# A change to a kernel

A Trainium2 kernel in Tile for eight cores. Each change is traced through the code before it is run; then its result is given, and at the end why.

## The reference

~~~python
import numpy as np
import jax
import jax.numpy as jnp
def _softmax(x, axis=-1):
    return jax.nn.softmax(x, axis=axis)
def _gelu(x):
    return jax.nn.gelu(x, approximate=True)
def _silu(x):
    return jax.nn.silu(x)
def _sigmoid(x):
    return jax.nn.sigmoid(x)
def _layernorm(x, axis=-1, eps=1e-05):
    m = jnp.mean(x, axis=axis, keepdims=True)
    v = jnp.var(x, axis=axis, keepdims=True)
    return (x - m) / jnp.sqrt(v + eps)
def _scatter_add(tgt, idx, src, axis=0):
    return tgt.at[idx].add(src)
def _segment_sum(src, seg, n):
    return jax.ops.segment_sum(src, seg, n)
kernel_name = 'mk_adaln_ffn_d1_seqx_r4_936328'
def setup_float32(seed: int=0):
    np.random.seed(seed)
    _w = jnp.asarray
    def _rec_inputs():
        import jax
        import jax.numpy as jnp
        _rk = jax.random.key(0)
        x = -1.394e-06 + 0.9999 * jax.random.normal(jax.random.fold_in(_rk, 1), (16, 256, 512), jnp.float32)
        _lenS = 256 - jax.random.randint(jax.random.fold_in(_rk, 7), (16,), 0, max(1, 256 // 4) + 1, jnp.int32)
        _lenS2 = 256 - jax.random.randint(jax.random.fold_in(_rk, 8), (16,), 0, max(1, 256 // 4) + 1, jnp.int32)
        cond_2048 = -0.00499425 + 1.0058 * jax.random.normal(jax.random.fold_in(_rk, 11), (16, 512), jnp.float32)
        return (x, cond_2048)
    x, cond_2048 = _rec_inputs()
    def _L0_cond_setup():
        import jax, jax.numpy as jnp
        import numpy as np
        B, T, D = (16, 128, 512)
        key = jax.random.key(0)
        k0, k1, k2, k3 = jax.random.split(key, 4)
        scale = 1.0 / np.sqrt(D)
        return {'initial_state': jax.random.normal(k0, (B, D), jnp.float32), 'inputs': jax.random.normal(k1, (B, T, D), jnp.float32), 'W_ih': jax.random.normal(k2, (D, 3 * D), jnp.float32) * scale, 'W_hh': jax.random.normal(k3, (D, 3 * D), jnp.float32) * scale, 'b_ih': jnp.zeros((3 * D,), jnp.float32), 'b_hh': jnp.zeros((3 * D,), jnp.float32)}
    _L0_cond_all = _L0_cond_setup()
    _L0_cond_in = {k: v for k, v in _L0_cond_all.items() if k in ('W_ih', 'W_hh', 'b_ih', 'b_hh')}
    del _L0_cond_all
    def _L0_ffn_setup():
        import jax, jax.numpy as jnp
        import numpy as np
        TOP_K = 2
        key = jax.random.key(0)
        ks = jax.random.split(key, 5)
        B, T, D, E, H = (4, 512, 512, 8, 352)
        s = 1.0 / np.sqrt(D)
        sh = 1.0 / np.sqrt(H)
        return {'x': jax.random.normal(ks[0], (B, T, D), dtype=jnp.float32), 'Wg': jax.random.normal(ks[1], (E, D), dtype=jnp.float32) * s, 'W1': jax.random.normal(ks[2], (E, H, D), dtype=jnp.float32) * s, 'W2': jax.random.normal(ks[3], (E, H, D), dtype=jnp.float32) * s, 'W3': jax.random.normal(ks[4], (E, D, H), dtype=jnp.float32) * sh}
    _L0_ffn_all = _L0_ffn_setup()
    _L0_ffn_in = {k: v for k, v in _L0_ffn_all.items() if k in ('Wg', 'W1', 'W2', 'W3')}
    del _L0_ffn_all
    return {'x': x, 'cond_2048': cond_2048, 'L0_cond_W_ih': _L0_cond_in['W_ih'], 'L0_cond_W_hh': _L0_cond_in['W_hh'], 'L0_cond_b_ih': _L0_cond_in['b_ih'], 'L0_cond_b_hh': _L0_cond_in['b_hh'], 'L0_ffn_Wg': _L0_ffn_in['Wg'], 'L0_ffn_W1': _L0_ffn_in['W1'], 'L0_ffn_W2': _L0_ffn_in['W2'], 'L0_ffn_W3': _L0_ffn_in['W3']}
def reference_float32(x, cond_2048, L0_cond_W_ih, L0_cond_W_hh, L0_cond_b_ih, L0_cond_b_hh, L0_ffn_Wg, L0_ffn_W1, L0_ffn_W2, L0_ffn_W3):
    import jax
    import jax.numpy as jnp
    def _L0_cond_ref(initial_state, inputs, W_ih, W_hh, b_ih, b_hh):
        import jax, jax.numpy as jnp
        import numpy as np
        B, T, D = (16, 128, 512)
        def cell(h, x):
            gi = x @ W_ih + b_ih
            gh = h @ W_hh + b_hh
            i_r, i_z, i_n = jnp.split(gi, 3, axis=-1)
            h_r, h_z, h_n = jnp.split(gh, 3, axis=-1)
            r = jax.nn.sigmoid(i_r + h_r)
            z = jax.nn.sigmoid(i_z + h_z)
            n = jnp.tanh(i_n + r * h_n)
            h_new = (1.0 - z) * n + z * h
            return (h_new, h_new)
        xs = jnp.swapaxes(inputs, 0, 1)
        _, hs = jax.lax.scan(cell, initial_state, xs)
        return jnp.swapaxes(hs, 0, 1)
    def _L0_ffn_ref(x, Wg, W1, W2, W3):
        import jax, jax.numpy as jnp
        import numpy as np
        TOP_K = 2
        E = Wg.shape[0]
        scores = jnp.einsum('btd,ed->bte', x, Wg)
        topk_s, topk_i = jax.lax.top_k(scores, TOP_K)
        probs = jax.nn.softmax(topk_s, axis=-1)
        onehot = (topk_i[..., None] == jnp.arange(E)).astype(x.dtype)
        w = jnp.einsum('btk,btke->bte', probs, onehot)
        y = jnp.zeros_like(x)
        for e in range(E):
            h = jax.nn.silu(jnp.einsum('btd,hd->bth', x, W1[e])) * jnp.einsum('btd,hd->bth', x, W2[e])
            y = y + w[..., e:e + 1] * jnp.einsum('bth,dh->btd', h, W3[e])
        return y
    x = x + _L0_ffn_ref(_L0_cond_ref(cond_2048, x, L0_cond_W_ih, L0_cond_W_hh, L0_cond_b_ih, L0_cond_b_hh), L0_ffn_Wg, L0_ffn_W1, L0_ffn_W2, L0_ffn_W3)
    return x
_drawn_inputs = setup_float32
def setup_float32(seed=0):
    import zlib
    import numpy as np
    out = dict(_drawn_inputs(seed))
    spreads = {'L0_cond_b_ih': (0.0, 0.1), 'L0_cond_b_hh': (0.0, 0.323)}
    factors = {'cond_2048': 3.616}
    for name, (base, spread) in spreads.items():
        noise = np.random.default_rng([zlib.crc32(name.encode()), seed]).standard_normal(out[name].shape)
        drawn = base * np.exp(spread * noise) if base else spread * noise
        out[name] = jnp.asarray(drawn.astype(out[name].dtype))
    for name, factor in factors.items():
        out[name] = (out[name] * factor).astype(out[name].dtype)
    return out
def setup_inputs():
    return {k: jnp.asarray(v).astype(jnp.bfloat16) for k, v in setup_float32(0).items()}
def reference(**inputs):
    out = reference_float32(**{k: v.astype(jnp.float32) for k, v in inputs.items()})
    return jax.tree.map(lambda v: v.astype(jnp.bfloat16), out)
~~~

## The kernel

This version passes the check below. Lines that stand in the diff are not repeated here, as marked.

~~~python
import concourse.bass as bass
import concourse.tile as tile
from concourse import mybir
from concourse.libnrt import PhysicalAddress, get_dma_mask_from_physical, logical_to_physical_core_id
from concourse.masks import make_identity
ACT = mybir.ActivationFunctionType
OP = mybir.AluOpType
F32 = mybir.dt.float32
BF = mybir.dt.bfloat16
L = 8
C = 32
# ... lines 12 to 17 stand in the diff
    ax = ("core_a", "core_b", "hbm")
    return {"x": (ax, None, None), "cond_2048": (ax, None)}
def kernel(tc: tile.TileContext, ins: dict, outs: list) -> None:
    nc = tc.nc
    x, cond = ins["x"], ins["cond_2048"]
    wih, whh = ins["L0_cond_W_ih"], ins["L0_cond_W_hh"]
    bih, bhh = ins["L0_cond_b_ih"], ins["L0_cond_b_hh"]
    wg, w1, w2, w3 = ins["L0_ffn_Wg"], ins["L0_ffn_W1"], ins["L0_ffn_W2"], ins["L0_ffn_W3"]
    out = outs[0]
    NT = 24
    with tc.sbuf_pool(name="const", bufs=1) as cp, tc.sbuf_pool(name="work", bufs=2) as wp:
        w3g = tc.sbuf_pool(name="gru", bufs=1)
        w3p = w3g.__enter__()
        w3sg = tc.sbuf_pool(name="w3s", bufs=2)
        w3s = w3sg.__enter__()
        stage = cp.tile([128, 128], BF, name="stage")
        nc.vector.memset(stage[:], 0.0)
        nc.scalar.dma_start(out=stage[0:8, :], in_=cond[:, :].rearrange("b (k p) -> (b k) p", p=128))
        nc.scalar.dma_start(out=stage[8:20, :], in_=bih[:].rearrange("(m p) -> m p", p=128))
        nc.scalar.dma_start(out=stage[20:32, :], in_=bhh[:].rearrange("(m p) -> m p", p=128))
        nc.scalar.dma_start(out=stage[32:64, :], in_=wg[:, :].rearrange("e (k p) -> (e k) p", p=128))
        xt = w3p.tile([128, 4, 512], BF, name="xt")
        xf = x[:, :, :].rearrange("b t d -> (b t) d")
        for k in range(4):
            nc.sync.dma_start_transpose(out=xt[:, k, :], in_=xf[:, k * 128:(k + 1) * 128])
        wih_s = w3p.tile([128, 4, 1536], BF, name="wih_s")
        whh_s = w3p.tile([128, 4, 1536], BF, name="whh_s")
        last = None
        for k in range(4):
            nc.scalar.dma_start(out=wih_s[:, k, :], in_=wih[k * 128:(k + 1) * 128, :])
        for k in range(4):
            last = nc.scalar.dma_start(out=whh_s[:, k, :], in_=whh[k * 128:(k + 1) * 128, :])
        def late(i):
            tc.add_manual_dep(i.ins, last.ins.name, mybir.DependencyInfo(mybir.DependencyClass.Sync, mybir.DependencyReason.DATA), reason="recurrent weights first")
        w1t = cp.tile([128, 4, 2848], BF, name="w1t")
        w2t = cp.tile([128, 4, 2848], BF, name="w2t")
        nc.gpsimd.memset(w1t[:, :, 2816:2848], 0.0)
        nc.gpsimd.memset(w2t[:, :, 2816:2848], 0.0)
        w3t = cp.tile([128, NT, 512], BF, name="w3t")
        w1f = w1[:, :, :].rearrange("e h d -> (e h) d")
        w2f = w2[:, :, :].rearrange("e h d -> (e h) d")
        w1f = w1[:, :, :].rearrange("e h d -> (e h) d")
        w2f = w2[:, :, :].rearrange("e h d -> (e h) d")
        for k in range(4):
            late(nc.sync.dma_start_transpose(out=w1t[:, k, 0:2816], in_=w1f[:, k * 128:(k + 1) * 128]))
            late(nc.sync.dma_start_transpose(out=w2t[:, k, 0:2816], in_=w2f[:, k * 128:(k + 1) * 128]))
        for k in range(4):
            t = w3s.tile([128, 8, 384], BF, name="w3n")
            nc.gpsimd.memset(t[:, :, 352:384], 0.0)
            late(nc.sync.dma_start(out=t[:, :, 0:352], in_=w3[:, k * 128:(k + 1) * 128, :].rearrange("e p h -> p e h")))
            late(nc.sync.dma_start_transpose(out=w3t[:, :, k * 128:(k + 1) * 128],
                                        in_=t[:].rearrange("p e h -> p (e h)")))
        xres = cp.tile([128, 4, 512], BF, name="xres")
        xv = x[:, :, :].rearrange("b (c l) d -> (b c) l d", l=L)
        for lo in range(2):
            late(nc.sync.dma_start(out=xres[lo * 64:(lo + 1) * 64, :, :], in_=xv[:, lo:L:2, :]))
        ident = cp.tile([128, 128], BF, name="ident")
        make_identity(nc, ident[:])
        ones = cp.tile([128, 1], BF, name="ones")
        nc.vector.memset(ones[:], 1.0)
        iota8 = cp.tile([128, 8], F32, name="iota8")
        nc.gpsimd.iota(iota8[:], pattern=[[1, 8]], base=0, channel_multiplier=0,
                       allow_small_or_imprecise_dtypes=True)
# ... lines 81 to 88 stand in the diff
        before = cp.tile([128, 128], BF, name="before")
        nc.gpsimd.affine_select(out=before[:], in_=allone[:], compare_op=OP.is_gt, fill=0.0, base=0,
                                pattern=[[1, 128]], channel_multiplier=-1)
        pcol = cp.tile([128, 8], F32, name="pcol")
        nc.gpsimd.memset(pcol[:], 1.0)
        nc.gpsimd.affine_select(out=pcol[:], in_=pcol[:], compare_op=OP.is_ge, fill=0.0, base=0,
                                pattern=[[-16, 8]], channel_multiplier=1)
        nc.gpsimd.affine_select(out=pcol[:], in_=pcol[:], compare_op=OP.is_ge, fill=0.0, base=15,
                                pattern=[[16, 8]], channel_multiplier=-1)
        mod16 = cp.tile([128, 8, 16], F32, name="mod16")
        prow = cp.tile([128, 8, 16], F32, name="prow")
        nc.gpsimd.iota(mod16[:], pattern=[[0, 8], [1, 16]], base=0, channel_multiplier=0,
                       allow_small_or_imprecise_dtypes=True)
        pmod = cp.tile([128, 1], F32, name="pmod")
        nc.gpsimd.iota(pmod[:], pattern=[[0, 1]], base=0, channel_multiplier=1,
                       allow_small_or_imprecise_dtypes=True)
        pdiv = cp.tile([128, 8], F32, name="pdiv")
        psum16 = cp.tile([128, 1], F32, name="psum16")
        nc.vector.tensor_tensor(out=pdiv[:], in0=pcol[:], in1=iota8[:], op=OP.mult)
        nc.vector.tensor_reduce(out=psum16[:], in_=pdiv[:], axis=mybir.AxisListType.X, op=OP.add)
        nc.vector.scalar_tensor_tensor(out=pmod[:], in0=psum16[:], scalar=-16.0, in1=pmod[:], op0=OP.mult, op1=OP.add)
# ... lines 110 to 126 stand in the diff
        for i in range(2):
            nc.vector.memset(hsx[i][:], 0.0)
        ha = cp.tile([128, 2, L, NC], BF, name="ha")
        hb = cp.tile([128, 2, L, NC], BF, name="hb")
        hh = [ha, hb]
        brz = cp.tile([128, 12], F32, name="brz")
        bhn = cp.tile([128, 4, NC], BF, name="bhn")
        wgt = cp.tile([128, 4, 8], BF, name="wgt")
        gi = w3p.tile([128, 12, L, NC], BF, name="gi")
        with tc.psum_pool(name="ps0", bufs=1) as ps0, tc.psum_pool(name="ps1", bufs=4) as ps1:
            stp = ps0.tile([128, 128], BF, name="stp")
            nc.tensor.transpose(stp[:], stage[:], ident[:])
            nc.vector.tensor_copy(out=brz[:], in_=stp[:, 8:20])
            nc.vector.tensor_tensor(out=brz[:, 0:8], in0=brz[:, 0:8], in1=stp[:, 20:28], op=OP.add)
            for kt in range(4):
                nc.vector.tensor_copy(out=bhn[:, kt, :], in_=stp[:, 28 + kt:29 + kt].to_broadcast([128, NC]))
            nc.vector.tensor_copy(out=wgt[:], in_=stp[:, 32:64].rearrange("p (e k) -> p k e", k=4))
            for i in range(2):
                nc.vector.tensor_copy(out=hsx[i][:, :, :, 1], in_=stp[:, 0:8].rearrange("p (b k) -> p k b", k=4))
            for m in range(12):
                g = ps1.tile([128, 512], F32, name="g")
                for k in range(4):
                    nc.tensor.matmul(g[:], lhsT=wih_s[:, k, m * 128:(m + 1) * 128], rhs=xt[:, k, :],
                                     start=(k == 0), stop=(k == 3))
                src = g[:].rearrange("p (n l) -> p l n", l=L)
                if m % 2:
                    nc.vector.tensor_scalar(out=gi[:, m], in0=src, scalar1=brz[:, m:m + 1], scalar2=None, op0=OP.add)
                else:
                    nc.scalar.activation(out=gi[:, m], in_=src, func=ACT.Identity, bias=brz[:, m:m + 1])
        def hs(k):
            return hh[k // 2][:, k % 2].rearrange("p l n -> p (l n)")
# ... lines 158 to 164 stand in the diff
        gate = {(g, X): bank[i][:, 0:2 * NC].rearrange("p (m n) -> p m n", m=2)
                for i, (g, X) in enumerate((g, X) for g in "rnz" for X in range(2))}
        def score(j):
            cols = slice(j * 128, (j + 1) * 128)
# ... lines 169 to 230 stand in the diff
                def hk(k):
                    if l == 0:
                        return prev[:, k, :, 1:33]
                    return hh[k // 2][:, k % 2, l - 1, :]
                def hold(X):
                    if l == 0:
                        return prev[:, 2 * X:2 * X + 2, :, 1:33]
                    return hh[X][:, :, l - 1, :].rearrange("p k (b c) -> p k b c", b=NB)
                def hnew(X):
                    if l < L - 1:
                        return hh[X][:, :, l, :].rearrange("p k (b c) -> p k b c", b=NB)
                    return cur[:, 2 * X:2 * X + 2, :, 2:34]
                cell(hk, hold, hnew, lambda m: gi[:, m:m + 2, l, :])
            def cell(hk, hold, hnew, gin):
                ps = gate
                def inject(gname, X):
                    m0 = {"r": 0, "z": 4, "n": 8}[gname]
                    src = bhn[:, 2 * X:2 * X + 2, :] if gname == "n" else gin(m0 + 2 * X)
                    nc.tensor.matmul(ps[gname, X], lhsT=ident[:], rhs=src, start=True, stop=False, skip_group_check=True)
                def mm(gname, X, ks):
                    m0 = {"r": 0, "z": 4, "n": 8}[gname] + 2 * X
                    for mi in range(2):
                        for k in ks:
                            nc.tensor.matmul(ps[gname, X][:, mi, :],
                                             lhsT=whh_s[:, k, (m0 + mi) * 128:(m0 + mi + 1) * 128],
                                             rhs=hk(k), start=False, stop=False, skip_group_check=True)
                KA, KB, KK = (0, 1), (2, 3), (0, 1, 2, 3)
                inject("r", 0)
                inject("n", 0)
                inject("r", 1)
                inject("z", 1)
                inject("z", 0)
                mm("r", 1, KA)
                mm("r", 0, KA)
                mm("n", 0, KA)
                mm("z", 0, KA)
                mm("r", 0, KB)
                mm("z", 0, KB)
                mm("n", 0, KB)
                mm("r", 1, KB)
                inject("n", 1)
                mm("n", 1, KA)
                mm("n", 1, KB)
                mm("z", 1, KB)
                mm("z", 1, KA)
                T = {}
                for X in range(2):
                    for nm in ("r", "z", "zc", "u", "n", "v", "w"):
                        T[nm, X] = wp.tile([128, 2, NC], BF, name=f"{nm}{X}")
                def sig(g, X, scale=1.0, dst=None):
                    nc.scalar.activation(out=T[dst or g, X][:], in_=ps[g, X], func=ACT.Sigmoid, scale=scale)
                def tanh(X):
                    nc.scalar.activation(out=T["n", X][:], in_=T["u", X][:], func=ACT.Tanh)
                def f4(a):
                    return a.rearrange("p k (b c) -> p k b c", b=NB)
                def umul(X):
                    nc.vector.tensor_tensor(out=T["u", X][:], in0=ps["n", X], in1=T["r", X][:], op=OP.mult)
                def uadd(X):
                    nc.vector.tensor_tensor(out=T["u", X][:], in0=T["u", X][:], in1=gin(8 + 2 * X), op=OP.add)
                def vmul(X):
                    nc.vector.tensor_tensor(out=f4(T["v", X][:]), in0=f4(T["z", X][:]), in1=hold(X), op=OP.mult)
                def wmul(X):
                    nc.vector.tensor_tensor(out=T["w", X][:], in0=T["zc", X][:], in1=T["n", X][:], op=OP.mult)
                def hadd(X):
                    nc.vector.tensor_tensor(out=hnew(X), in0=f4(T["v", X][:]), in1=f4(T["w", X][:]), op=OP.add)
                sig("r", 0)
                sig("r", 1)
                sig("z", 0)
                sig("z", 0, -1.0, "zc")
                umul(0)
                uadd(0)
                umul(1)
                vmul(0)
                uadd(1)
                tanh(0)
                sig("z", 1)
                sig("z", 1, -1.0, "zc")
                tanh(1)
                wmul(0)
                hadd(0)
                vmul(1)
                wmul(1)
                hadd(1)
            for p in range(PASSES):
                one_pass(hsx[(p + 1) % 2], hsx[p % 2], p == PASSES - 1)
            e0, e1 = hsx[0][:, :, :, 2:33], hsx[1][:, :, :, 2:33]
            d = wp.tile([128, 4, NB, 31], BF, name="d")
            d2 = wp.tile([128, 4, NB, 31], BF, name="d2")
            q2 = wp.tile([128, 4, NB, 31], BF, name="q2")
            chk = sm[0:1, 144:144 + 31 * NB].rearrange("p (b c) -> p b c", b=NB)
            for X in range(2):
                ks = slice(2 * X, 2 * X + 2)
                nc.vector.tensor_tensor(out=d[:, ks], in0=e1[:, ks], in1=e0[:, ks], op=OP.subtract)
                nc.vector.tensor_tensor(out=d2[:, ks], in0=d[:, ks], in1=d[:, ks], op=OP.mult)
                for k in (2 * X, 2 * X + 1):
                    nc.scalar.activation(out=q2[:, k], in_=e1[:, k], func=ACT.Square, scale=TOL ** 0.5)
            for k in range(4):
                nc.tensor.matmul(chk, lhsT=ones[:], rhs=d2[:, k], start=(k == 0), stop=False, skip_group_check=True)
                nc.tensor.matmul(chk, lhsT=neg1[:], rhs=q2[:, k], start=False, stop=(k == 3), skip_group_check=True)
            cm = wp.tile([1, 1], F32, name="cm")
# ... lines 331 to 337 stand in the diff
                with tc.For_i(0, C - PASSES, 1):
                    nc.vector.tensor_copy(out=st, in_=hsx[1][:, :, :, 1:33])
                    with tc.For_i(0, L, 1) as l:
                        cell(lambda k: st[:, k], lambda X: st[:, 2 * X:2 * X + 2], lambda X: st[:, 2 * X:2 * X + 2],
                             lambda m: gi[:, m:m + 2, bass.ds(l, 1), :].rearrange("p m l n -> p m (l n)"))
                        for X in range(2):
# ... lines 344 to 353 stand in the diff
        w3sg.__exit__(None, None, None)
        w3g.__exit__(None, None, None)
        evg = tc.sbuf_pool(name="moe", bufs=1, reuse_waits="tile")
        evp = evg.__enter__()
        wq = tc.sbuf_pool(name="moew", bufs=3, reuse_waits="tile")
        mp = wq.__enter__()
        every = [evp.tile([128, 8, 512], BF, name=f"every{j}") for j in range(4)]
        why = "a count of at most CAP tokens, at least one after the max with 1"
# ... lines 362 to 378 stand in the diff
            ov = out[:, :, :].rearrange("(r b) (c l) d -> (b c) r l d", r=8, l=L)
            def send(j):
                for arm in tc.SwitchCoreId([mybir.EngineType.Pool, mybir.EngineType.SP], n=256):
                    rank = arm.logical % 8
                    first = arm.logical - rank
                    phys = [logical_to_physical_core_id(first + r, arm.pa.node_id) for r in range(8)]
                    if rank:
                        to = PhysicalAddress.from_phys(phys[0])
                        cc.remote_dma(every[j][:, rank, :], every[j][:, 0, :], remote_sem=cc.sems[j], local_sem=None,
                                      pid=to.pnc, routing_id=to.rid,
                                      dma_engine_mask=get_dma_mask_from_physical(arm.pa.phys, phys[0]))
                    else:
                        if j == 0:
                            cc.wait_entry_barrier(synchronizes=[every[0][:]])
                        got = sum(bin(get_dma_mask_from_physical(p, phys[0])).count("1") for p in phys[1:])
                        cc.wait_inc(cc.sems[j], got, acquire=[every[j][:]])
                        for lo in range(2):
                            nc.sync.dma_start(out=ov[:, :, 2 * j + lo, :], in_=every[j][lo * 64:(lo + 1) * 64, :, :])
            hg, gs = {}, {}
            abt = [t[:].rearrange("p (w n) -> p w n", w=2) for t in bank[0:3]]
            gyt = [t[:].rearrange("p (w n) -> p w n", w=2) for t in bank[3:6]]
            turnc = [0]
            def gy():
                turnc[0] += 1
# ... lines 403 to 430 stand in the diff
                    for w, wt in enumerate((w1t, w2t)):
# ... lines 432 to 438 stand in the diff
                                         in_=ab[:, 0, :].shape_from_register(an[e]), func=ACT.Silu)
                    nc.vector.tensor_tensor(out=gs[i][:, t, :], in0=ab[:, 1, :], in1=st[:, :], op=OP.mult)
            def down(i):
                hf, e = divmod(i, 8)
                for m2 in range(2):
                    y = gy()
                    for mi in range(2):
                        m = 2 * m2 + mi
                        for t, h0 in enumerate((0, 128, 256)):
                            nc.tensor.matmul(y[:, mi, :].shape_from_register(pn[i]),
                                             lhsT=w3t[:, e * 3 + t, m * 128:(m + 1) * 128],
# ... lines 450 to 464 stand in the diff
                    for k in range(4):
                        nc.tensor.transpose(tts[j][:, c, k * 128:(k + 1) * 128], gts[j // 2][:, j % 2, c, :, k], ident[:])
            def finish(j):
                tt = tts[j]
                a0 = mp.tile([128, 512], BF, name="a0")
                a1 = mp.tile([128, 512], BF, name="a1")
                nc.scalar.activation(out=a1[:], in_=tt[:, 1, :], func=ACT.Copy, scale=pr[:, 1, j:j + 1])
                nc.vector.scalar_tensor_tensor(out=a0[:], in0=tt[:, 0, :], scalar=pr[:, 0, j:j + 1], in1=xres[:, j, :],
                                               op0=OP.mult, op1=OP.add)
# ... lines 474 to 499 stand in the diff
            turn(3, tail)
            finish(2)
            finish(3)
            ccg.__exit__(None, None, None)
        pxg.__exit__(None, None, None)
        wq.__exit__(None, None, None)
        evg.__exit__(None, None, None)
~~~

## The check

Each version is built for the chip and then run in the instruction-level simulator with its race detector on. The run must end, and the outputs must be finite and agree with the reference within bounds. A version can fail by a data race, a semaphore race, a deadlock, NaN or inf, wrong values, a read of memory that it has not written, or a refusal by the build. The simulator fills memory that was never written with NaN and refuses most reads of bytes that still belong to an earlier tile. Tile gives a tile its slot at its first write; tiles of one tag take their slots in the order in which the code first writes them, while other ready work may be reordered; a deadlock over slots is found when the kernel is built.

## Change 1, to the kernel above

~~~diff
--- before.py
+++ after.py
@@ -12,6 +12,7 @@
 NB = 2
 NC = NB * C
 PASSES = 4
+RING = 8
 CAP = 256
 TOL = 2.0 ** -14
 def input_shard_spec():
@@ -81,8 +82,14 @@
         iota8e = cp.tile([128, 8], F32, name="iota8e")
         nc.gpsimd.iota(iota8e[:], pattern=[[CAP, 8]], base=0, channel_multiplier=0,
                        allow_small_or_imprecise_dtypes=True)
-        iotac = cp.tile([128, CAP], BF, name="iotac")
-        nc.gpsimd.iota(iotac[:], pattern=[[1, CAP]], base=0, channel_multiplier=0,
+        iotac = cp.tile([128, 128], BF, name="iotac")
+        nc.gpsimd.iota(iotac[:], pattern=[[1, 128]], base=0, channel_multiplier=0,
+                       allow_small_or_imprecise_dtypes=True)
+        iota16 = cp.tile([128, 128], BF, name="iota16")
+        nc.gpsimd.iota(iota16[:], pattern=[[0, 8], [1, 16]], base=0, channel_multiplier=0,
+                       allow_small_or_imprecise_dtypes=True)
+        tok2 = cp.tile([128, 2], F32, name="tok2")
+        nc.gpsimd.iota(tok2[:], pattern=[[256, 2]], base=0, channel_multiplier=2,
                        allow_small_or_imprecise_dtypes=True)
         allone = cp.tile([128, 128], BF, name="allone")
         nc.gpsimd.memset(allone[:], 1.0)
@@ -110,17 +117,20 @@
         nc.vector.tensor_scalar(out=prow[:], in0=mod16[:], scalar1=pmod[:], scalar2=None, op0=OP.is_equal)
         neg1 = cp.tile([128, 1], BF, name="neg1")
         nc.vector.memset(neg1[:], -1.0)
-        htok = cp.tile([128, 4, 512], BF, name="htok")
-        rk = cp.tile([128, 4, 8], F32, name="rk")
+        hs4 = cp.tile([128, 512, 4], BF, name="hs4")
+        hgr = [cp.tile([128, CAP + 1, 4], BF, name=f"hg{i}") for i in range(RING)]
+        gidx = [cp.tile([128, 129], mybir.dt.uint16, name=f"gidx{i}") for i in range(2)]
+        for t in gidx:
+            nc.gpsimd.memset(t[:, 128:129], 0)
         pr = cp.tile([128, 2, 4], F32, name="pr")
         cidx = cp.tile([128, 4, 2, 8], mybir.dt.uint16, name="cidx")
-        cnt = cp.tile([1, 16], mybir.dt.int32, name="cnt")
+        cnt = cp.tile([1, 18], mybir.dt.int32, name="cnt")
         mx = cp.tile([128, 4, 8], F32, name="mx")
         ix = cp.tile([128, 4, 8], mybir.dt.uint32, name="ix")
         s_all = [cp.tile([128, CAP], BF, name=f"s{i}") for i in range(3)]
         for t in s_all:
             nc.gpsimd.memset(t[:], 0.0)
-        yv = [cp.tile([128, 8 * CAP, 4], BF, name=f"yv{i}") for i in range(2)]
+        yv = [cp.tile([128, CAP, 8, 4], BF, name=f"yv{i}") for i in range(2)]
         for t in yv:
             nc.gpsimd.memset(t[:], 0.0)
         hsx = [cp.tile([128, 4, NB, 34], BF, name=f"hsx{i}") for i in range(2)]
@@ -158,7 +168,8 @@
         pxg = tc.psum_pool(name="psx", bufs=1)
         px = pxg.__enter__()
         sm = px.tile([128, 512], F32, name="sm")
-        tht = px.tile([128, 2, 512], BF, name="tht")
+        lists = px.tile([128, 512], F32, name="lists")
+        tht = lists[:].bitcast(BF).rearrange("p (c d) -> p c d", c=2)
         bank = [px.tile([128, 512], F32, name=f"bank{i}") for i in range(6)]
         for t in bank[0:3]:
             nc.vector.memset(t[:, CAP:2 * CAP], 0.0)
@@ -169,62 +180,111 @@
             sc = sm[:, j * 8:(j + 1) * 8]
             for k in range(4):
                 nc.tensor.matmul(sc, lhsT=hs(k)[:, cols], rhs=wgt[:, k, :], start=(k == 0), stop=(k == 3), skip_group_check=True)
-            for k in range(4):
-                nc.tensor.transpose(tht[:, j % 2, k * 128:(k + 1) * 128], hs(k)[:, cols], ident[:])
-            for q in range(2):
-                nc.scalar.copy(out=htok[:, j, q * 256:(q + 1) * 256], in_=tht[:, j % 2, q * 256:(q + 1) * 256])
             scs = wp.tile([128, 8], F32, name="scs")
             nc.vector.tensor_copy(out=scs[:], in_=sc)
             nc.vector.max(out=mx[:, j, :], in_=scs[:])
             nc.vector.max_index(out=ix[:, j, :], in_max=mx[:, j, :], in_values=scs[:])
-        def route(hf):
+        def spread(j, engs):
+            for X in range(2):
+                src = hh[X][:, :, 2 * j:2 * j + 2, :].rearrange("p k l n -> p k (l n)")
+                dst = hs4[:, j * 128:(j + 1) * 128, 2 * X:2 * X + 2].rearrange("p n k -> p k n")
+                if engs[X] is nc.scalar:
+                    nc.scalar.copy(out=dst, in_=src)
+                else:
+                    engs[X].tensor_copy(out=dst, in_=src)
+        rt = {}
+        def route1(hf, ve):
             js = slice(2 * hf, 2 * hf + 2)
             ixf = wp.tile([128, 2, 2], F32, name="ixf")
-            nc.vector.tensor_copy(out=ixf[:], in_=ix[:, js, 0:2].rearrange("p j c -> p c j"))
+            ve.tensor_copy(out=ixf[:], in_=ix[:, js, 0:2].rearrange("p j c -> p c j"))
             oc = wp.tile([128, 2, 2, 8], F32, name="oc")
             nc.vector.tensor_tensor(out=oc[:].rearrange("p c j e -> p (c j) e"),
-                                    in0=ixf[:].rearrange("p c j -> p (c j)").unsqueeze(2).to_broadcast([128, 4, 8]),
-                                    in1=iota8[:].unsqueeze(1).to_broadcast([128, 4, 8]), op=OP.is_equal)
+                             in0=ixf[:].rearrange("p c j -> p (c j)").unsqueeze(2).to_broadcast([128, 4, 8]),
+                             in1=iota8[:].unsqueeze(1).to_broadcast([128, 4, 8]), op=OP.is_equal)
             oo = wp.tile([128, 2, 8], BF, name="oo")
-            nc.vector.tensor_tensor(out=oo[:], in0=oc[:, 0], in1=oc[:, 1], op=OP.add)
+            ve.tensor_tensor(out=oo[:], in0=oc[:, 0], in1=oc[:, 1], op=OP.add)
+            rt[hf] = oc, oo
+        def route2(hf, ve):
+            js = slice(2 * hf, 2 * hf + 2)
+            oc, oo = rt[hf]
             rp = sm[:, 32 + hf * 16:48 + hf * 16].rearrange("p (j e) -> p j e", e=8)
             nc.tensor.matmul(rp, lhsT=before[:], rhs=oo[:], start=True, stop=False, skip_group_check=True)
             nc.tensor.matmul(rp[:, 1, :], lhsT=allone[:], rhs=oo[:, 0, :], start=False, stop=True, skip_group_check=True)
             tot = sm[0:1, 64 + hf * 8:72 + hf * 8]
             for q in range(2):
                 nc.tensor.matmul(tot, lhsT=ones[:], rhs=oo[:, q, :], start=(q == 0), stop=(q == 1), skip_group_check=True)
-            om = wp.tile([128, 2, 8], F32, name="om")
-            nc.vector.scalar_tensor_tensor(out=om[:], in0=rp, scalar=1.0, in1=oo[:], op0=OP.add, op1=OP.mult)
-            nc.vector.tensor_scalar(out=rk[:, js, :], in0=om[:], scalar1=-1.0, scalar2=None, op0=OP.add)
-            nc.vector.tensor_scalar(out=cnt[:, hf * 8:hf * 8 + 8], in0=tot, scalar1=1.0, scalar2=None, op0=OP.max)
-            dm = wp.tile([128, 2], F32, name="dm")
-            nc.vector.tensor_tensor(out=dm[:], in0=mx[:, js, 0], in1=mx[:, js, 1], op=OP.subtract)
-            th = wp.tile([128, 2], F32, name="th")
-            nc.scalar.activation(out=th[:], in_=dm[:], func=ACT.Tanh, scale=0.5)
             at = wp.tile([128, 2, 8], F32, name="at")
             nc.vector.tensor_tensor(out=at[:], in0=rp, in1=iota8e[:].unsqueeze(1).to_broadcast([128, 2, 8]), op=OP.add)
             sl = wp.tile([128, 2, 2, 8], F32, name="sl")
             nc.vector.tensor_tensor(out=sl[:].rearrange("p c j e -> p c (j e)"), in0=oc[:].rearrange("p c j e -> p c (j e)"),
-                                    in1=at[:].rearrange("p j e -> p (j e)").unsqueeze(1).to_broadcast([128, 2, 16]), op=OP.mult)
+                             in1=at[:].rearrange("p j e -> p (j e)").unsqueeze(1).to_broadcast([128, 2, 16]), op=OP.mult)
             so = wp.tile([128, 2, 2], F32, name="so")
             nc.vector.tensor_reduce(out=so[:].rearrange("p j c -> p c j"), in_=sl[:], axis=mybir.AxisListType.X, op=OP.add)
+            sof = so[:].rearrange("p j c -> p (j c)")
+            hi0 = wp.tile([128, 4], F32, name="hi0")
+            hi = wp.tile([128, 4], F32, name="hi")
+            lo = wp.tile([128, 4], F32, name="lo")
+            nc.vector.tensor_scalar(out=hi0[:], in0=sof, scalar1=1.0 / 16, scalar2=-15.0 / 32, op0=OP.mult, op1=OP.add)
+            nc.vector.tensor_scalar(out=hi0[:], in0=hi0[:], scalar1=1.5 * 2.0 ** 23, scalar2=None, op0=OP.add)
+            nc.vector.tensor_scalar(out=hi[:], in0=hi0[:], scalar1=-1.5 * 2.0 ** 23, scalar2=None, op0=OP.add)
+            nc.vector.scalar_tensor_tensor(out=lo[:], in0=hi[:], scalar=-16.0, in1=sof, op0=OP.mult, op1=OP.add)
+            lh = wp.tile([128, 4, 128], BF, name="lh")
+            hh_ = wp.tile([128, 4, 128], BF, name="hh_")
+            for q in range(4):
+                nc.vector.tensor_scalar(out=lh[:, q, :], in0=iota16[:], scalar1=lo[:, q:q + 1], scalar2=None, op0=OP.is_equal)
+                nc.vector.tensor_scalar(out=hh_[:, q, :], in0=iotac[:], scalar1=hi[:, q:q + 1], scalar2=tok2[:, q // 2:q // 2 + 1],
+                                 op0=OP.is_equal, op1=OP.mult)
+            nc.vector.tensor_scalar(out=cnt[:, hf * 8:hf * 8 + 8], in0=tot, scalar1=1.0, scalar2=None, op0=OP.max)
+            nc.vector.tensor_reduce(out=cnt[:, 16 + hf:17 + hf], in_=cnt[:, hf * 8:hf * 8 + 8], axis=mybir.AxisListType.X, op=OP.max)
+            rt[hf] = hi, lo, so, sof, lh, hh_
+        def route3(hf, ve):
+            js = slice(2 * hf, 2 * hf + 2)
+            hi, lo, so, sof, lh, hh_ = rt[hf]
+            gl = lists[:, hf * 128:hf * 128 + 128]
+            for q in range(4):
+                nc.tensor.matmul(gl, lhsT=lh[:, q, :], rhs=hh_[:, q, :],
+                                 start=(q == 0), stop=(q == 3), skip_group_check=True)
+            nc.vector.tensor_copy(out=gidx[hf][:, 0:128], in_=gl)
+        def route4(hf, ve):
+            js = slice(2 * hf, 2 * hf + 2)
+            hi, lo, so, sof, lh, hh_ = rt[hf]
+            ef = wp.tile([128, 2, 2], F32, name="ef")
+            ve.tensor_scalar(out=ef[:], in0=ix[:, js, 0:2], scalar1=1.0 - 8.0 * CAP, scalar2=None, op0=OP.mult)
+            yo = wp.tile([128, 4], F32, name="yo")
+            nc.vector.scalar_tensor_tensor(out=yo[:], in0=sof, scalar=8.0, in1=ef[:].rearrange("p j c -> p (j c)"), op0=OP.mult, op1=OP.add)
             sb = wp.tile([128, 4, 8], F32, name="sb")
-            nc.vector.scalar_tensor_tensor(out=sb[:], in0=so[:].rearrange("p j c -> p (j c)").unsqueeze(2).to_broadcast([128, 4, 8]),
-                                           scalar=2.0, in1=pcol[:].unsqueeze(1).to_broadcast([128, 4, 8]),
-                                           op0=OP.mult, op1=OP.mult)
+            nc.vector.scalar_tensor_tensor(out=sb[:], in0=yo[:].unsqueeze(2).to_broadcast([128, 4, 8]),
+                                    scalar=2.0, in1=pcol[:].unsqueeze(1).to_broadcast([128, 4, 8]),
+                                    op0=OP.mult, op1=OP.mult)
             lst = sm[:, 80 + hf * 32:112 + hf * 32]
             nc.tensor.matmul(lst, lhsT=prow[:].rearrange("p a b -> p (a b)"), rhs=sb[:].rearrange("p a b -> p (a b)"),
                              start=True, stop=True, skip_group_check=True)
             nc.vector.tensor_copy(out=cidx[:, js].rearrange("p j c s -> p (j c s)"), in_=lst)
+            dm = wp.tile([128, 2], F32, name="dm")
+            ve.tensor_tensor(out=dm[:], in0=mx[:, js, 0], in1=mx[:, js, 1], op=OP.subtract)
+            th = wp.tile([128, 2], F32, name="th")
+            nc.scalar.activation(out=th[:], in_=dm[:], func=ACT.Tanh, scale=0.5)
             for c in range(2):
-                nc.vector.tensor_scalar(out=pr[:, c, js], in0=th[:], scalar1=0.5 - c, scalar2=0.5, op0=OP.mult, op1=OP.add)
+                ve.tensor_scalar(out=pr[:, c, js], in0=th[:], scalar1=0.5 - c, scalar2=0.5, op0=OP.mult, op1=OP.add)
+        def gather(i):
+            hf, e = divmod(i, 8)
+            nc.gpsimd.indirect_copy(out=hgr[i % RING][:].rearrange("p n k -> p (n k)").bitcast(F32).rearrange("p (n k) -> p n k", k=2),
+                                    data=hs4[:, hf * 256:hf * 256 + 256, :].rearrange("p n k -> p (n k)").bitcast(F32).rearrange("p (n k) -> p n k", k=2),
+                                    idxs=gidx[hf][:, e * 16:e * 16 + 17], i_know_this_is_slow=True)
         if True:
             def one_pass(prev, cur, last=False):
                 for l in range(L):
-                    if last and l in (3, 5):
-                        score((l - 3) // 2)
-                    if last and l == 6:
-                        route(0)
+                    if last and l == 2:
+                        score(0)
+                        spread(0, (nc.gpsimd, nc.gpsimd))
+                    if last and l == 4:
+                        score(1)
+                        spread(1, (nc.gpsimd, nc.gpsimd))
+                        route1(0, nc.gpsimd)
+                    if last and l == 5:
+                        route2(0, nc.gpsimd)
+                    if last and l == 7:
+                        route3(0, nc.gpsimd)
                     with tc.manual_schedule(engines={mybir.EngineType.PE, mybir.EngineType.Activation, mybir.EngineType.DVE}):
                         step(prev, cur, l)
             def step(prev, cur, l):
@@ -331,7 +391,9 @@
             ci = wp.tile([1, 1], mybir.dt.int32, name="ci")
             nc.vector.tensor_reduce(out=cm[:], in_=chk, axis=mybir.AxisListType.XY, op=OP.max)
             nc.vector.tensor_scalar(out=ci[:], in0=cm[:], scalar1=0.0, scalar2=None, op0=OP.is_gt)
-            nc.scalar.preload_act_table(ACT.Silu)
+            route4(0, nc.gpsimd)
+            for i in range(4):
+                gather(i)
             flag = nc.values_load(ci[:], min_val=0, max_val=1)
             with tc.If(flag > 0, preferred_fallthrough_block=False):
                 st = hsx[0][:, :, :, 0:32]
@@ -344,10 +406,14 @@
                             nc.vector.tensor_copy(out=hh[X][:, :, bass.ds(l, 1), :].rearrange("p k l (b c) -> p k (l b) c", b=NB),
                                                   in_=st[:, 2 * X:2 * X + 2])
                     nc.vector.tensor_copy(out=hsx[1][:, :, :, 2:34], in_=st)
-                score(0)
-                score(1)
-                route(0)
-                nc.scalar.preload_act_table(ACT.Silu)
+                for j in range(2):
+                    score(j)
+                    spread(j, (nc.gpsimd, nc.gpsimd))
+                for part in (route1, route2, route3, route4):
+                    part(0, nc.gpsimd)
+                for i in range(4):
+                    gather(i)
+            nc.scalar.preload_act_table(ACT.Silu)
         for X in range(2):
             nc.vector.tensor_copy(out=hh[X][:, :, L - 1, :].rearrange("p k (b c) -> p k b c", b=NB),
                                   in_=hsx[1][:, 2 * X:2 * X + 2, :, 2:34])
@@ -362,17 +428,17 @@
         cv = [None] * 16
         def counts(hf):
             _, v = nc.values_load_multi_w_load_instructions(
-                cnt[0:1, hf * 8:hf * 8 + 8], engines=[mybir.EngineType.PE, mybir.EngineType.Activation, mybir.EngineType.DVE], min_val=1, max_val=CAP,
+                cnt[0:1, hf * 8:hf * 8 + 8], engines=[mybir.EngineType.PE, mybir.EngineType.Activation], min_val=1, max_val=CAP,
                 skip_runtime_bounds_check_because=why)
             cv[hf * 8:hf * 8 + 8] = v
             for i in range(hf * 8, hf * 8 + 8, 4):
                 nc.tensor.move_shape(pn[i:i + 4], [[(1, cv[i + q])] for q in range(4)])
-                nc.vector.move_shape(dn[i:i + 4], [[(1, cv[i + q])] for q in range(4)])
+                nc.tensor.move_shape(pg[i:i + 4], [[(4, cv[i + q])] for q in range(4)])
         pn = [nc.tensor.shape_register(i) for i in range(16)]
+        pg = [nc.tensor.shape_register(16 + i) for i in range(16)]
         an = [nc.scalar.shape_register(i) for i in range(8)]
         a2 = [nc.scalar.shape_register(8 + i) for i in range(8)]
         ay = [nc.scalar.shape_register(16 + i) for i in range(8)]
-        dn = [nc.vector.shape_register(i) for i in range(16)]
         if True:
             ccg = tc.collective(replica_groups=[list(range(8))], shared_outs=[t[:] for t in every], sems=4)
             cc = ccg.__enter__()
@@ -403,28 +469,10 @@
                 return gyt[turnc[0] % 3]
             def shapes(i):
                 e = i % 8
-                nc.scalar.move_shape([an[e], a2[e], ay[e]], [[(1, cv[i])], [(1, cv[i]), (CAP, 2)], [(4, cv[i]), (1, 2)]])
-            def gather(i):
+                nc.scalar.move_shape([an[e], a2[e], ay[e]], [[(1, cv[i])], [(1, cv[i]), (CAP, 2)], [(32, cv[i]), (1, 2)]])
+            def up(i):
                 hf, e = divmod(i, 8)
                 shapes(i)
-                oh = mp.tile([128, 2, CAP], BF, name="oh")
-                for q in range(2):
-                    nc.vector.tensor_scalar(out=oh[:, q, :].shape_from_register(dn[i]), in0=iotac[:].shape_from_register(dn[i]),
-                                            scalar1=rk[:, 2 * hf + q, e:e + 1], scalar2=None, op0=OP.is_equal)
-                hg[i] = mp.tile([128, 4, CAP], BF, name="hg")
-                for m2 in range(2):
-                    g = gy()
-                    for mi in range(2):
-                        m = 2 * m2 + mi
-                        for q in range(2):
-                            nc.tensor.matmul(g[:, mi, :].shape_from_register(pn[i]),
-                                             lhsT=htok[:, 2 * hf + q, m * 128:(m + 1) * 128],
-                                             rhs=oh[:, q, :].shape_from_register(pn[i]),
-                                             start=(q == 0), stop=(q == 1), skip_group_check=True)
-                    nc.scalar.activation(out=hg[i][:, 2 * m2:2 * m2 + 2, :].shape_from_register(a2[e]),
-                                         in_=g.shape_from_register(a2[e]), func=ACT.Copy)
-            def up(i):
-                hf, e = divmod(i, 8)
                 gs[i] = mp.tile([128, 3, CAP], BF, name="gs")
                 for t, h0 in enumerate((0, 128, 256)):
                     ab = abt[t]
@@ -432,7 +480,7 @@
                         for k in range(4):
                             nc.tensor.matmul(ab[:, w, :].shape_from_register(pn[i]),
                                              lhsT=wt[:, k, e * 352 + h0:e * 352 + h0 + 128],
-                                             rhs=hg[i][:, k, :].shape_from_register(pn[i]),
+                                             rhs=hgr[i % RING][:, 0:CAP, k].shape_from_register(pg[i]),
                                              start=(k == 0), stop=(k == 3), skip_group_check=True)
                     st = s_all[t]
                     nc.scalar.activation(out=st[:, :].shape_from_register(an[e]),
@@ -450,15 +498,22 @@
                                              rhs=gs[i][:, t, :].shape_from_register(pn[i]),
                                              start=(t == 0), stop=(t == 2), skip_group_check=True)
                     nc.scalar.activation(
-                        out=yv[hf][:, e * CAP:(e + 1) * CAP, 2 * m2:2 * m2 + 2].rearrange("p s k -> p k s").shape_from_register(ay[e]),
+                        out=yv[hf][:, :, e, 2 * m2:2 * m2 + 2].rearrange("p s k -> p k s").shape_from_register(ay[e]),
                         in_=y.shape_from_register(a2[e]), func=ACT.Copy)
             gts, tts = {}, {}
             def pick(hf):
                 gt = mp.tile([128, 2, 2, 128, 4], BF, name="gt")
                 gts[hf] = gt
-                nc.gpsimd.indirect_copy(out=gt[:].rearrange("p a c n k -> p (a c n) k").bitcast(F32), data=yv[hf][:].bitcast(F32),
-                                        idxs=cidx[:, 2 * hf:2 * hf + 2].rearrange("p j c s -> p (j c s)"),
-                                        i_know_this_is_slow=True)
+                def read(n):
+                    nc.gpsimd.indirect_copy(out=gt[:].rearrange("p a c n k -> p (a c n) k").bitcast(F32),
+                                            data=yv[hf][:, 0:n].rearrange("p s e k -> p (s e) k").bitcast(F32),
+                                            idxs=cidx[:, 2 * hf:2 * hf + 2].rearrange("p j c s -> p (j c s)"),
+                                            i_know_this_is_slow=True)
+                top = nc.values_load(cnt[0:1, 16 + hf:17 + hf], engines=[mybir.EngineType.Pool], min_val=1, max_val=CAP)
+                with tc.If(top > 88) as cmp:
+                    read(CAP)
+                with cmp.Else():
+                    read(88)
             def turn(j, tt):
                 tts[j] = tt
                 for c in range(2):
@@ -474,26 +529,34 @@
                 nc.vector.tensor_tensor(out=every[j][:, 0, :], in0=a0[:], in1=a1[:], op=OP.add)
                 send(j)
             counts(0)
-            gather(0)
+            for i in range(4, 8):
+                gather(i)
             for i in range(17):
-                if i == 7:
-                    counts(1)
-                if i + 1 < 16:
-                    gather(i + 1)
                 if i < 16:
                     up(i)
-                if i in (13, 15):
-                    finish((i - 13) // 2)
                 if i >= 1:
                     down(i - 1)
-                if i in (1, 2):
-                    score(i + 1)
+                if i in (0, 1):
+                    score(i + 2)
+                    spread(i + 2, (nc.scalar, nc.vector))
+                if i == 1:
+                    route1(1, nc.vector)
+                    route2(1, nc.vector)
+                if i == 2:
+                    route3(1, nc.vector)
                 if i == 3:
-                    route(1)
-                if i == 8:
+                    route4(1, nc.vector)
+                    for q in range(8, 12):
+                        gather(q)
+                if 3 < i < 8:
+                    gather(i + 8)
+                if i == 6:
+                    counts(1)
+                if i == 12:
                     pick(0)
-                if i in (12, 14):
-                    turn((i - 12) // 2, tht)
+                if i in (14, 15):
+                    turn(i - 14, tht)
+                    finish(i - 14)
             pick(1)
             tail = bank[3][:].bitcast(BF).rearrange("p (c d) -> p c d", c=2)
             turn(2, tht)
~~~

### Trace

1. Hunks in order.
 - `RING = 8` is added.
 - `iotac` shrinks to 128 columns; `iota16` and `tok2` are new.
 - `htok` and `rk` go. `hs4`, eight `hgr`, and two `gidx` arrive; `cnt` has 18 columns; `yv` becomes `[CAP, 8, 4]`.
 - PSUM tile `tht` becomes a bf16 view of an F32 tile `lists`.
 - `score` loses its transposes. `spread`, `route1..4` and a Pool `gather` are new.
 - The last pass calls them at l = 2, 4, 5, 7; `route4` and four gathers precede the `If`; the fallback repeats all.
 - DVE shape registers go, PE registers 16..31 (`pg`) come; `ay` gets stride 32.
 - The one-hot gather goes; `up` reads `hgr`; `pick` branches on Pool; the main loop is reordered.

2. Last-pass sources. `score(0)` and `spread(0)` stand before step 2 and read l = 0, 1; `score(1)` and `spread(1)` stand before step 4 and read l = 2, 3. `hnew` has written `hh[X][:, :, l, :]` for those in the same pass. For X, j the source is `[128, 2, 128]`, and so is the destination `hs4[:, j*128:(j+1)*128, 2X:2X+2]` seen as `p k n`. Blocks j = 2 and 3 come at i = 0 and 1, after the copy of `hsx[1]` into `hh` at L-1. Every `hs4` byte is written before its gather.

3. Are the Pool operands legal? `ixf`, `oo`, `ef`, `dm`, `pr` and the spreads all read and write SBUF. The PSUM reads (`sc`, `rp`, `tot`, `gl`, `lst`) stay on `nc.vector`. The rule that GpSimd cannot touch PSUM is kept.

4. Is the slot list right? With so = 256e + r, `hi0` is (so - 7.5)/16; adding and subtracting 1.5·2^23 in separate F32 writes rounds it. For r = 0 the fraction is -0.469, for 15 it is +0.469, so hi = so // 16 and lo = so % 16. At so = 2047, hi = 127, inside `iotac`'s 128. `tok2` = 2p + 256q; its largest value, 510, is 255·2 and exact in bf16. The matmul puts 2·token at row m with m % 16 = lo, column hi. Distinct tokens of an expert have distinct ranks, and a token's two experts differ, so one term at most meets each cell. `hh_`'s q//2 is j because `sof` is `(j c)`. Both pointer scalars are F32. This closes exactly.

5. Are gather indices or outputs out of bounds or unwritten? Expert e uses columns 16e..16e+16: 17·16 = 272 indices for 257 outputs, which is 257 rounded up to 16. For e = 7 column 128 is memset to 0; for others it is the next expert's first column. Empty cells are 0. Largest index 510 plus inner 1 is below 512 F32 words. The existing `pick` uses the same doubled-index convention with an inner dimension of 2. Consecutive Pool instructions do not order the Q7 cores, but the matmul's list is replicated per 16 partitions and Tile places waits on tile dependencies.

6. Ring. Gathers 0..3 precede the `If`, 4..7 the main loop; 8..11 come at i = 3 after `up(3)`, overwriting slots 0..3; `gather(12)` follows `up(4)` at i = 4, `gather(15)` follows `up(7)`. Each overwrite follows its reader in program order, and these are plain named tiles, so the WAR edge is tracked. `up(8)` comes at i = 8, after `gather(8)`.

7. Shapes. `hgr[..., 0:CAP, k]` steps 4 elements, matching `pg`'s `(4, cv)`. `yv[:, :, e, 2m2:2m2+2]` steps 32 per slot, matching `ay`'s `(32, cv), (1, 2)`. `counts(1)` runs at i = 6, before `up(8)`; `cnt[8:16]` is written in `route2(1)` at i = 1. `shapes(i)` now stands in `up(i)`, before its first `an[e]`; `down(i-1)` uses another e. No DVE instruction still uses `dn`. Whether PE has 32 shape registers, the Trainium skill does not say; ACT already uses 24 in the passing code.

8. Is the new `yv` index right? `yo` = 8(256e + r) - 2047e = 8r + e, which is row (slot, expert) of `(s e)`. Doubled, at most 4094. With `top <= 88`, r ≤ 87, so the row is at most 703 < 88·8 = 704. `top` is the maximum of the half's counts, so the short read covers every index. Empty `yv` is zeroed earlier.

9. Could an interleaved `start=True` clear another group's bits? `lst` of `route4(0)` follows the `chk` group in bank `sm`, and its inputs are ready early. If the scheduler put it between `chk` matmuls, it would clear their has_written bits on the whole bank. Tile keeps two TensorE accesses of one bank in queue order, so `lst` stays behind `chk`. `rp` and `tot` are two groups issued one after the other, as before. In `lists`, `gl` for hf 0 and 1 are separate complete groups, copied to `gidx` before `turn(0)` at i = 14 overwrites the bank through `tht`, a view of the same tile and so tracked.

10. Banks: `sm`, `lists` and six `bank` tiles are eight, as with `tht` before.

11. SBUF, padded to 32 bytes. Const: 70400 through stage, `w1t`, `w2t`, `w3t`; 77088 through `xres`, iotas, masks and `neg1`; `hs4` 81184; `hgr` 8·2080 gives 97824; `gidx` 98400; `pr`..`ix` 98912; `s_all` 100448; `yv` 133216; `hsx`, `ha`, `hb` 138400; `brz`, `bhn`, `wgt` 139040. Work: gate tiles 3584, `d`, `d2`, `q2` 1536, the routing and check tiles 2912, so 8032·2 = 16064. GRU phase: 40960 + 12288, total 208352. MoE phase: `every` 32768 plus 3·(1536 + 4096 + 2048) = 23040, total 210912. Against about 208 KiB both fit, the tighter by about 1,900 bytes.

12. `pick`'s branch. `gt` is first written inside the `If` and again in the `Else`; both write all 512 rows. The body has only Pool instructions and `top` is loaded on Pool. An `If` schedules as one unit, and `gt` has two allocations on three buffers, so no slot cycle. `Else` directly follows. `cnt[16+hf]` is written in `route2`. `pick(0)` at i = 12 follows `down(7)` at i = 8; `pick(1)` follows `down(15)` at i = 16.

13. Tails. `turn(0)`, `finish(0)` at 14 and `turn(1)`, `finish(1)` at 15 share `tht`; each finish reads before the next turn writes, in program order, and then `turn(2, tht)` follows. `route4(1)` wrote `pr` for j = 2, 3 at i = 3. The fallback recomputes `hs4`, `gidx`, `cnt`, `cidx`, `pr` and hgr 0..3 in order before leaving the `If`.

14. Weighing. No fault follows from the printed lines. The riskiest new access is the short read `yv[:, 0:88]`, closed by `top > 88` with rows 8r + e ≤ 703. The remaining risk lies in builder limits: the Pool-only `If` holding a tile's first write, 32 PE shape registers, and about 1,900 bytes of room. The forecast is a pass.

Verdict before the run: it passes the check (chance of passing: 77 in 100).

### Result

The version passed the check.

## Why change 1 passed

A near version gave wrong values:

~~~text
AssertionError: relative error 2.415250e-01 > 2e-2
assert 0.2415250006684744 < 0.02
~~~

From that version to this one:

~~~diff
--- before.py
+++ after.py
@@ -226,5 +226,6 @@
             lo = wp.tile([128, 4], F32, name="lo")
             nc.vector.tensor_scalar(out=hi0[:], in0=sof, scalar1=1.0 / 16, scalar2=-15.0 / 32, op0=OP.mult, op1=OP.add)
-            nc.vector.tensor_scalar(out=hi[:], in0=hi0[:], scalar1=2.0 ** 23, scalar2=-(2.0 ** 23), op0=OP.add, op1=OP.add)
+            nc.vector.tensor_scalar(out=hi0[:], in0=hi0[:], scalar1=1.5 * 2.0 ** 23, scalar2=None, op0=OP.add)
+            nc.vector.tensor_scalar(out=hi[:], in0=hi0[:], scalar1=-1.5 * 2.0 ** 23, scalar2=None, op0=OP.add)
             nc.vector.scalar_tensor_tensor(out=lo[:], in0=hi[:], scalar=-16.0, in1=sof, op0=OP.mult, op1=OP.add)
             lh = wp.tile([128, 4, 128], BF, name="lh")
@@ -546,6 +547,8 @@
                 if i == 3:
                     route4(1, nc.vector)
-                    for q in range(8, 16):
+                    for q in range(8, 12):
                         gather(q)
+                if 3 < i < 8:
+                    gather(i + 8)
                 if i == 6:
                     counts(1)
~~~

Two places could break: the ring order and the rounding. With `RING = 8`, `gather(8)` to `gather(15)` reuse slots 0 to 7. At `i == 3` only `up(0)` to `up(3)` have been written. The near version's `for q in range(8, 16)` there overwrites slots 4 to 7 before `up(4)` to `up(7)` read `hgr[i % RING]`, so experts 4 to 7 of half 0 get half 1's tokens. `Tile` keeps conflicting accesses of one `hgr` tile in the order the code writes, so nothing races and finite wrong values result. The passing lines `range(8, 12)` and `if 3 < i < 8: gather(i + 8)` put each refill after its reader. This rule comes from the code.

The other hunk repairs a second fault. For expert 0, `hi0` = (r − 7.5)/16 is negative for r = 0 to 7. Added to 2^23 it falls below 2^23, where fp32 spacing is 0.5, so r = 0 to 3 give `hi` = −0.5, which no `iotac` column equals: four slots per half lose their token. At 1.5·2^23 the spacing is 1 on both sides, and a separate F32 write fixes the rounding.

The message, relative error 0.2415 against 0.02, does not separate the two; each alone is not run. The ring is likely the larger share, with four of sixteen expert blocks wrong.

On a chip. No chip run of this version is shown, and a pass in the simulator leaves that open.

The trace in hindsight. The forecast was right. Step 6 decided it: "8..11 come at i = 3 after `up(3)`", and `gather(12)` follows `up(4)`. Step 4 covers the rounding, with fractions −0.469 and +0.469. Recounted: 1.5·2^23 leaves spacing 1; 87·8 + 7 = 703; about 208 KiB less 210912 leaves about 1,900 bytes.

Step 9 rested on the queue order of TensorE accesses, which keeps `lst` behind `chk`, since both lie in the one bank of `sm`. The pass shows only that this build did no harm in the simulator. The run also settles the doubts about 32 PE shape registers, the first write of `gt` inside the `If`, and the space. Step 14 ranked the short `yv` read above the ring refill.

To carry over. When a change refills a ring of tiles, list for each refill the last reader of the same slot and check that it is written earlier. When it rounds by adding a large constant, test the most negative input against the fp32 spacing below that constant.
